# A change to a kernel

A Trainium2 kernel in raw Bass. Each change is traced through the code before it is run; then its result is given, and at the end why.

## The reference

~~~python
import numpy as np
import jax
import jax.numpy as jnp
def _softmax(x, axis=-1):
    return jax.nn.softmax(x, axis=axis)
def _gelu(x):
    return jax.nn.gelu(x, approximate=True)
def _silu(x):
    return jax.nn.silu(x)
def _sigmoid(x):
    return jax.nn.sigmoid(x)
def _layernorm(x, axis=-1, eps=1e-05):
    m = jnp.mean(x, axis=axis, keepdims=True)
    v = jnp.var(x, axis=axis, keepdims=True)
    return (x - m) / jnp.sqrt(v + eps)
def _scatter_add(tgt, idx, src, axis=0):
    return tgt.at[idx].add(src)
def _segment_sum(src, seg, n):
    return jax.ops.segment_sum(src, seg, n)
kernel_name = 'mk_cond_resid_d1_seqx_r2_b8e4bc'
def setup_inputs(seed: int=0):
    np.random.seed(seed)
    _w = jnp.asarray
    def _rec_inputs():
        import jax
        import jax.numpy as jnp
        _rk = jax.random.key(seed)
        x = 7.22e-05 + 1 * jax.random.normal(jax.random.fold_in(_rk, 1), (128, 128, 512), jnp.float32)
        _lenS = 128 - jax.random.randint(jax.random.fold_in(_rk, 7), (128,), 0, max(1, 128 // 4) + 1, jnp.int32)
        _lenS2 = 128 - jax.random.randint(jax.random.fold_in(_rk, 8), (128,), 0, max(1, 128 // 4) + 1, jnp.int32)
        cond_8 = jax.random.uniform(jax.random.fold_in(_rk, 11), (128, 8), jnp.float32, 0.0, 0.999837)
        return (x, cond_8)
    x, cond_8 = _rec_inputs()
    def _L0_cond_setup():
        import jax, jax.numpy as jnp
        import numpy as np
        key = jax.random.key(seed)
        k1, k2, k3, k4, k5 = jax.random.split(key, 5)
        B, N, T, O, G = (32, 128, 512, 512, 8)
        x = jax.random.normal(k1, (B, N, T), dtype=jnp.float32)
        y = jax.random.uniform(k2, (B, G), dtype=jnp.float32)
        weight = jax.random.normal(k3, (G, O, T), dtype=jnp.float32) * (1.0 / np.sqrt(T))
        mask = jax.random.uniform(k4, (O, T), dtype=jnp.float32)
        bias = jax.random.normal(k5, (O,), dtype=jnp.float32)
        return {'x': x, 'y': y, 'weight': weight, 'mask': mask, 'bias': bias}
    _L0_cond_all = _L0_cond_setup()
    _L0_cond_in = {k: v for k, v in _L0_cond_all.items() if k in ('weight', 'mask', 'bias')}
    del _L0_cond_all
    return {'x': x, 'cond_8': cond_8, 'L0_cond_weight': _L0_cond_in['weight'], 'L0_cond_mask': _L0_cond_in['mask'], 'L0_cond_bias': _L0_cond_in['bias']}
def reference(x, cond_8, L0_cond_weight, L0_cond_mask, L0_cond_bias):
    import jax
    import jax.numpy as jnp
    def _L0_cond_ref(x, y, weight, mask, bias):
        import jax, jax.numpy as jnp
        import numpy as np
        masked_w = weight * mask[None, :, :]
        w_bot = jnp.einsum('bg,got->bot', y, masked_w)
        return jnp.einsum('bnt,bot->bno', x, w_bot) + bias
    x = x + _L0_cond_ref(x, cond_8, L0_cond_weight, L0_cond_mask, L0_cond_bias)
    return x
_drawn_inputs = setup_inputs
def setup_inputs(seed=0):
    import zlib
    import numpy as np
    out = dict(_drawn_inputs(seed))
    spreads = {}
    factors = {}
    for name, (base, spread) in spreads.items():
        noise = np.random.default_rng([zlib.crc32(name.encode()), seed]).standard_normal(out[name].shape)
        drawn = base * np.exp(spread * noise) if base else spread * noise
        out[name] = jnp.asarray(drawn.astype(out[name].dtype))
    for name, factor in factors.items():
        out[name] = (out[name] * factor).astype(out[name].dtype)
    return out
~~~

## The kernel

This version passes the check below.

~~~python
import concourse.bass as bass
from concourse import mybir
from contextlib import ExitStack
P = 128
NB, NN, NT, NO, NG = 128, 128, 512, 512, 8
W = 32
SL = 256
SLICES = NO // SL
WINDOWS = NB // W
KT = NT // P
UNITS = WINDOWS * SLICES
GB = 2
GROUPS = W // GB
STEPS = UNITS * GROUPS
CO = 16
CS = SL // CO
BURSTS = UNITS * CS
TR = 32
TO = TR // NG
TILES = P // TR
BANK = 512
BANKS = 8
assert CS == GROUPS
XRING = 10
MASKN = 2
OUTB = 6
WARM = 7
HALF = CS // 2
EARLY = GROUPS // 2
SOON = 3
PIECES = [(0, _g, 0, HALF) for _g in range(EARLY)] + [(0, _g, HALF, CS) for _g in range(EARLY)]
PIECES += [(0, _g, 0, CS) for _g in range(EARLY, GROUPS)]
PIECES += [(_u, _g, 0, CS) for _u in range(1, UNITS) for _g in range(GROUPS)]
LAST = len(PIECES) - 1
DONE_WITH = {(_u, _g): _m for _m, (_u, _g, _, _) in enumerate(PIECES)}
def bursts_before(m):
    if m < EARLY:
        return {2: (8, 9), 4: (10, 11), 6: (12, 13), 7: (14, 15)}.get(m, ())
    n = m - EARLY
    if n == 0:
        return (CS,)
    return () if n % 2 else tuple(b for b in (n + CS - 1, n + CS) if b < BURSTS)
AHEAD = {1, 3, 5, 7, 8, 10, 12, 14}
OWN_X = 2 * EARLY + GROUPS - EARLY
X_LEAD = 4
TAKEN = [(_b, _j) for _b in range(HALF) for _j in range(TILES)]
for _m in range(LAST + 1):
    TAKEN += [(_b, _j) for _b in bursts_before(_m) for _j in range(TILES)] + [(_m, None)]
TAKEN.append((LAST + 1, None))
BANK_OF = {_key: _i for _i, _key in enumerate(TAKEN)}
def on_vector(b, j):
    return j == 3 or j == 1 and b not in BY_VECTOR[:3]
def parts_of(b):
    if b % CS < CS - 1 and b != HALF - 1:
        return tuple((j, 0, GROUPS) for j in range(TILES))
    return tuple((j, at, end) for at, end in ((0, SOON), (SOON, GROUPS)) for j in range(TILES))
BY_VECTOR = (0, 1, 3, 7)
BY_POOL = tuple(_c for _c in range(CS) if _c not in BY_VECTOR)
DONE, _count = {}, [0, 0]
for _b in range(BURSTS):
    for _j, _, _g in parts_of(_b):
        _count[on_vector(_b, _j)] += 1
        DONE[_b, _j, _g] = _count[on_vector(_b, _j)]
LAST_UNIT = (WINDOWS - 1) * GROUPS
LOAD_W_AT = {LAST_UNIT - GROUPS + 14 + _c: _c for _c in range(0, CS, 2)}
def cond_resid_kernel(nc: bass.Bass, x, xn, w, mask, bias, yblk, eye, out):
    fp32 = mybir.dt.float32
    bf16 = mybir.dt.bfloat16
    ALU = mybir.AluOpType
    ACT = mybir.ActivationFunctionType
    ctx = ExitStack()
    with ctx:
        def sb(name, shape, dt):
            return ctx.enter_context(nc.sbuf_tensor(name, shape, dt))
        def sem(name):
            return ctx.enter_context(nc.semaphore(name))
        wbot = sb("wbot", [P, CS * GROUPS * KT * GB * CO], fp32)
        sums = wbot[:, :].rearrange("p (i q k h o) -> p i q k h o", i=CS, q=GROUPS, k=KT, h=GB)
        wm = sb("wm", [P, CS, NT], fp32)
        xs = sb("xs", [P, XRING, GB, KT, NN], fp32)
        staged = sb("staged", [P, OUTB, BANK], fp32)
        mask_sb = sb("mask_sb", [P, MASKN, NT], fp32)
        bias_sb = sb("bias_sb", [P, NO], fp32)
        y_sb = sb("y_sb", [P, WINDOWS, W * TO], fp32)
        eye_sb = sb("eye_sb", [P, P // CO + 1, P], bf16)
        ones_sb = eye_sb[:, P // CO, :]
        first_mask = xs[:, 2:2 + CS // 2, :, :, :].rearrange("p a b k n -> p (a b) (k n)")
        zeros = staged[:, 0, :].bitcast(bf16)
        ps = [ctx.enter_context(nc.psum_tensor(f"ps{i}", [P, BANK], fp32)) for i in range(BANKS)]
        s_zeros = sem("s_zeros")
        s_y = sem("s_y")
        s_y_rest = sem("s_y_rest")
        s_blank = sem("s_blank")
        s_eye = sem("s_eye")
        s_bias = sem("s_bias")
        s_w = [sem(f"s_w{i}") for i in range(CS)]
        s_mask = [sem(f"s_mask{i}") for i in range(CS)]
        s_mul_v = sem("s_mul_v")
        s_mul_p = sem("s_mul_p")
        s_x = [sem(f"s_x{i}") for i in range(XRING)]
        s_xn = [sem(f"s_xn{i}") for i in range(OUTB)]
        s_xb = sem("s_xb")
        s_s1 = sem("s_s1")
        s_ev_v = sem("s_ev_v")
        s_ev_a = sem("s_ev_a")
        s_s2 = sem("s_s2")
        s_o = sem("s_o")
        s_out = [sem(f"s_out{i}") for i in range(OUTB)]
        block = ctx.enter_context(nc.Block())
        def tile_ready(eng, b, j):
            eng.wait_ge(s_s1, b * TILES + j + 1)
            if b >= CS:
                u, c = divmod(b, CS)
                eng.wait_ge(s_s2, DONE_WITH[u - 1, c] + 1)
        def tile_place(b, j, first, end):
            u, c = divmod(b, CS)
            o = slice(j * TO, (j + 1) * TO)
            if u % 2:
                return sums[:, first:end, c, :, :, o].rearrange("p g k h o -> p (k h) g o")
            return sums[:, c, first:end, :, :, o].rearrange("p g k h o -> p (k h) g o")
        def tile_sums(b, j, first, end):
            return ps[BANK_OF[b, j] % BANKS][:, :].rearrange("p (a g o) -> p a g o", g=GROUPS, o=TO)[:, :, first:end, :]
        def tile_evicted(eng, b, j, end):
            eng.wait_ge(s_ev_v if on_vector(b, j) else s_ev_a, DONE[b, j, end])
        def masked(eng, s, c):
            if s == 0 and c in BY_VECTOR:
                eng.wait_ge(s_mul_v, BY_VECTOR.index(c) + 1)
            else:
                eng.wait_ge(s_mul_p, len(BY_POOL) + c + 1 if s else BY_POOL.index(c) + 1)
        def multiply_mask(eng, s, c):
            lead = LEAD[c] if s == 0 else c - c % 2
            eng.wait_ge(s_w[lead], 16 * (s + 1))
            eng.wait_ge(s_mask[lead], 16 * (s + 1))
            by = first_mask[:, c, :] if s == 0 else mask_sb[:, c % MASKN, :]
            return eng.tensor_tensor(wm[:, c, :], wm[:, c, :], by, ALU.mult)
        def rows_of(array, m):
            u, g, c, end = PIECES[m]
            return array[u * GROUPS + g, :, c * CO * GB:end * CO * GB]
        def staged_of(m):
            u, g, c, end = PIECES[m]
            return staged[:, m % OUTB, 0:(end - c) * CO * GB]
        def stored(eng, m):
            eng.wait_ge(s_out[m % OUTB], 16 * (m // OUTB + 1))
        @block.sync
        def _(eng):
            def load_w(s, c, count):
                if s:
                    eng.wait_ge(s_s1, ((WINDOWS * s - 1) * CS + c + count) * TILES)
                eng.dma_start(wm[:, c:c + count, :], w[s, :, c:c + count, :]).then_inc(s_w[c], 16)
                if s:
                    if c >= MASKN:
                        masked(eng, s, c - 1)
                    eng.dma_start(mask_sb[:, 0:count, :], mask[s, :, c:c + count, :]).then_inc(s_mask[c], 16)
                elif c:
                    eng.dma_start(first_mask[:, c:c + count, :], mask[s, :, c:c + count, :]).then_inc(s_mask[c], 16)
            def load_x(n):
                if n >= XRING:
                    eng.wait_ge(s_s2, DONE_WITH[divmod(n - XRING, GROUPS)] + 1)
                elif n >= 2:
                    masked(eng, 0, n * 2 - 4)
                    masked(eng, 0, n * 2 - 3)
                u, g = divmod(n, GROUPS)
                eng.dma_start(xs[:, n % XRING, :, :, :], x[u % WINDOWS * GROUPS + g]).then_inc(s_x[n % XRING], 16)
            def load_xn(m):
                stored(eng, m - OUTB)
                eng.dma_start(staged_of(m), rows_of(xn, m)).then_inc(s_xn[m % OUTB], 16)
            for c in range(HALF):
                load_w(0, c, 1)
            load_x(0)
            load_x(1)
            load_w(0, 8, 2)
            load_x(2)
            load_x(3)
            load_w(0, 10, 2)
            load_x(4)
            load_x(5)
            load_w(0, 12, 2)
            load_x(6)
            load_w(0, 14, 2)
            for n in range(7, XRING):
                load_x(n)
            for n in range(XRING, STEPS):
                load_x(n)
                if n in LOAD_W_AT:
                    load_w(1, LOAD_W_AT[n], 2)
                m = DONE_WITH[divmod(n - XRING, GROUPS)] + X_LEAD
                if m >= OWN_X:
                    load_xn(m)
            for m in range(DONE_WITH[divmod(STEPS - 1 - XRING, GROUPS)] + X_LEAD + 1, LAST + 1):
                load_xn(m)
        @block.scalar
        def _(eng):
            def evict(b):
                for j, first, end in parts_of(b):
                    if not on_vector(b, j):
                        tile_ready(eng, b, j)
                        eng.activation(tile_place(b, j, first, end), tile_sums(b, j, first, end),
                                       ACT.Copy).then_inc(s_ev_a, 1)
            def store_out(m):
                eng.wait_ge(s_o, m + 1)
                eng.dma_start(rows_of(out, m), staged_of(m)).then_inc(s_out[m % OUTB], 16)
            def store_last():
                for h in range(GB):
                    eng.wait_ge(s_o, LAST + h + 1)
                    eng.dma_start(out[STEPS - 1, :, h * SL:(h + 1) * SL],
                                  staged[:, LAST % OUTB, h * SL:(h + 1) * SL]).then_inc(s_out[LAST % OUTB], 16)
            eng.dma_start(y_sb[:, 0, :], yblk[0]).then_inc(s_y, 16)
            eng.dma_start(first_mask[:, 0, :], mask[0, :, 0, :]).then_inc(s_mask[0], 16)
            eng.wait_ge(s_blank, 1)
            for j in range(TILES):
                eng.dma_start(eye_sb[j * TR:j * TR + TO, :, :].rearrange("p v t -> p (v t)").bitcast(fp32),
                              eye[j]).then_inc(s_eye, 16)
            for b in range(HALF):
                evict(b)
                if b == HALF - 3:
                    eng.dma_start(bias_sb[:, :], bass.AP(tensor=bias.tensor, offset=bias.offset,
                                                         ap=[[0, P], [1, NO]])).then_inc(s_bias, 16)
            kept = 0
            for m in range(LAST + 1):
                if m == 5:
                    eng.dma_start(y_sb[:, 1:WINDOWS, :],
                                  yblk[1:WINDOWS].rearrange("w p c -> p w c")).then_inc(s_y_rest, 16)
                for i, b in enumerate(bursts_before(m)):
                    evict(b)
                    if i == 0:
                        for t in range(kept, m):
                            store_out(t)
                        kept = m
                if m - kept >= 2:
                    for t in range(kept, m):
                        store_out(t)
                    kept = m
            for t in range(kept, LAST):
                store_out(t)
            store_last()
            for i in range(OUTB):
                count = len(range(i, LAST + 1, OUTB)) + (GB - 1 if i == LAST % OUTB else 0)
                eng.wait_ge(s_out[i], 16 * count)
        @block.gpsimd
        def _(eng):
            eng.memset(eye_sb[:, :, :].rearrange("p v t -> p (v t)").bitcast(fp32), 0.0).then_inc(s_blank, 1)
            for s in range(SLICES):
                for c in range(CS) if s else BY_POOL:
                    multiply_mask(eng, s, c).then_inc(s_mul_p, 1)
        @block.vector
        def _(eng):
            def evict(b):
                for j, first, end in parts_of(b):
                    if on_vector(b, j):
                        tile_ready(eng, b, j)
                        eng.tensor_copy(tile_place(b, j, first, end), tile_sums(b, j, first, end)).then_inc(s_ev_v, 1)
            def bias_of(m):
                u, g, c, end = PIECES[m]
                o = u // WINDOWS * SL + c * CO
                width = (end - c) * CO
                return bias_sb[:, o:o + width].unsqueeze(1).to_broadcast([P, GB, width])
            def by_batch(at):
                return at.rearrange("p (b o) -> p b o", b=GB)
            def add_bias_to_x(m):
                slot = m % OUTB
                eng.wait_ge(s_xn[slot], 16 * len(range(m, OWN_X - 1, -OUTB)))
                eng.tensor_tensor(by_batch(staged_of(m)), by_batch(staged_of(m)), bias_of(m), ALU.add).then_inc(s_xb, 1)
            def add_sums(m):
                if m == 0:
                    eng.wait_ge(s_bias, 16)
                if m >= OWN_X:
                    eng.wait_ge(s_xb, m - OWN_X + 1)
                elif m >= OUTB:
                    stored(eng, m - OUTB)
                if m < LAST:
                    eng.wait_ge(s_s2, m + 1)
                    at = by_batch(staged_of(m))
                    total = ps[BANK_OF[m, None] % BANKS][:, 0:staged_of(m).shape[1]]
                    eng.tensor_tensor(at, by_batch(total), at if m >= OWN_X else bias_of(m), ALU.add).then_inc(s_o, 1)
                    return
                for h in range(GB):
                    at = staged_of(m)[:, h * SL:(h + 1) * SL]
                    eng.wait_ge(s_s2, m + h + 1)
                    eng.tensor_tensor(at, ps[BANK_OF[m + h, None] % BANKS][:, 0:SL], at, ALU.add).then_inc(s_o, 1)
            eng.memset(staged[:, 0, :], 0.0).then_inc(s_zeros, 1)
            multiply_mask(eng, 0, 0).then_inc(s_mul_v, 1)
            for b in range(HALF):
                if b + 1 in BY_VECTOR:
                    multiply_mask(eng, 0, b + 1).then_inc(s_mul_v, 1)
                evict(b)
            for m in range(LAST + 1):
                for b in bursts_before(m):
                    evict(b)
                if OWN_X <= m + 2 <= LAST:
                    add_bias_to_x(m + 2)
                add_sums(m)
        @block.tensor
        def _(eng):
            def room(key):
                i = BANK_OF[key]
                if i >= BANKS:
                    b, j = TAKEN[i - BANKS]
                    if j is None:
                        eng.wait_ge(s_o, b + 1)
                    else:
                        tile_evicted(eng, b, j, GROUPS)
                return ps[i % BANKS]
            def burst(b):
                u, c = divmod(b, CS)
                s, win = divmod(u, WINDOWS)
                own = s * SL // P + c * CO // P
                rows = [slice(j * TR, (j + 1) * TR) for j in range(TILES)]
                bank = [ps[BANK_OF[b, j] % BANKS] for j in range(TILES)]
                ahead, behind = b in AHEAD, u == 0 and b not in AHEAD
                others = [k for k in range(KT) if k != own]
                def add_x():
                    if b == 0:
                        eng.wait_ge(s_eye, 16 * TILES)
                    for j in range(TILES):
                        if ahead:
                            room((b, j))
                        ins = eng.matmul(bank[j][:, own * P:(own + 1) * P], eye_sb[rows[j], c % (P // CO), :],
                                         ones_sb[rows[j], :], start=ahead, stop=behind)
                        if behind:
                            ins.then_inc(s_s1, 1)
                if b == 0:
                    eng.wait_ge(s_y, 16)
                if b == CS:
                    eng.wait_ge(s_y_rest, 16)
                if win == 0:
                    masked(eng, s, c)
                if ahead:
                    add_x()
                for k in [own] + others if ahead else others + [own]:
                    for j in range(TILES):
                        if not ahead and k == others[0]:
                            room((b, j))
                        ins = eng.matmul(bank[j][:, k * P:(k + 1) * P], wm[rows[j], c, k * P:(k + 1) * P],
                                         y_sb[rows[j], win, :], start=not (ahead and k == own),
                                         stop=not (behind and k == own))
                        if not behind and k == (others[-1] if ahead else own):
                            ins.then_inc(s_s1, 1)
                if behind:
                    add_x()
            def piece(m):
                u, g, c, end = PIECES[m]
                n = u * GROUPS + g
                width = (end - c) * CO
                eng.wait_ge(s_x[n % XRING], 16 * (n // XRING + 1))
                if g in (0, SOON):
                    for j in range(TILES):
                        tile_evicted(eng, u * CS + end - 1, j, GROUPS if g else SOON)
                bank = room((m, None))
                for h in range(GB):
                    if m == LAST and h:
                        bank = room((m + h, None))
                    at_h = 0 if m == LAST else h * width
                    for k in range(KT):
                        at = sums[:, g, c:end, k, h, :] if u % 2 else sums[:, c:end, g, k, h, :]
                        ins = eng.matmul(bank[:, at_h:at_h + width], xs[:, n % XRING, h, k, :], at,
                                         start=(k == 0), stop=(k == KT - 1))
                    if m == LAST or h == GB - 1:
                        ins.then_inc(s_s2, 1)
            eng.wait_ge(s_zeros, 1)
            for _ in range(WARM):
                eng.matmul(ps[BANKS - 1][:, :], zeros[:, 0:P], zeros[:, 0:BANK], start=True, stop=True)
            for b in range(HALF):
                burst(b)
            for m in range(LAST + 1):
                for b in bursts_before(m):
                    burst(b)
                piece(m)
LEAD = {_c: _c if _c < HALF else _c - _c % 2 for _c in range(CS)}
def kernel(x, cond_8, L0_cond_weight, L0_cond_mask, L0_cond_bias):
    import numpy as np
    import concourse.bacc as bacc
    from concourse.bass_utils import run_bass_kernel_spmd
    fp32 = mybir.dt.float32
    nc = bacc.Bacc("TRN2", target_bir_lowering=False, num_devices=1, dynamic_dma_scratch_size=64)
    y = np.asarray(cond_8).T
    a = {
        "x": np.asarray(x).reshape(NB // GB, GB, NN, KT, P).transpose(0, 4, 1, 3, 2),
        "xn": np.asarray(x).reshape(NB // GB, GB, NN, SLICES, SL).transpose(3, 0, 2, 1, 4).reshape(STEPS, NN, GB * SL),
        "w": np.asarray(L0_cond_weight).reshape(NG, SLICES, CS, CO, NT).transpose(1, 3, 0, 2, 4)
        .reshape(SLICES, P, CS, NT),
        "mask": np.broadcast_to(np.asarray(L0_cond_mask).reshape(SLICES, CS, CO, 1, NT).transpose(0, 2, 3, 1, 4),
                                (SLICES, CO, NG, CS, NT)).reshape(SLICES, P, CS, NT),
        "bias": np.asarray(L0_cond_bias),
    }
    blocks = np.zeros((WINDOWS, CO, NG, GB, GROUPS, TO), y.dtype)
    for o in range(CO):
        blocks[:, o, :, :, :, o % TO] = y.reshape(NG, WINDOWS, GROUPS, GB).transpose(1, 0, 3, 2)
    a["yblk"] = blocks.reshape(WINDOWS, P, W * TO)
    eye = np.zeros((TILES, TO, P // CO + 1, P), np.uint16)
    for j in range(TILES):
        for o in range(TO):
            eye[j, o, P // CO, o::TO] = 0x3F80
            for v in range(P // CO):
                eye[j, o, v, v * CO + j * TO + o] = 0x3F80
    a["eye"] = eye.reshape(TILES, TO, (P // CO + 1) * P).view(np.float32)
    arrays, aps = {}, {}
    for name, v in a.items():
        arrays[f"in_{name}"] = v = np.ascontiguousarray(v)
        aps[name] = nc.dram_tensor(f"in_{name}", v.shape, mybir.dt.from_np(v.dtype), kind="ExternalInput").ap()
    out = nc.dram_tensor("out", (STEPS, NN, GB * SL), fp32, kind="ExternalOutput").ap()
    cond_resid_kernel(nc, aps["x"], aps["xn"], aps["w"], aps["mask"], aps["bias"], aps["yblk"], aps["eye"], out)
    r = run_bass_kernel_spmd(nc, [arrays], core_ids=[0])
    got = r.results[0]["out"].reshape(SLICES, NB // GB, NN, GB, SL)
    full = np.ascontiguousarray(got.transpose(1, 3, 2, 0, 4)).reshape(NB, NN, NO)
    first = got[0, :EARLY].reshape(EARLY, NN, 2, GB, SL // 2).transpose(0, 3, 1, 2, 4)
    full[:EARLY * GB, :, :SL] = first.reshape(EARLY * GB, NN, SL)
    return full
~~~

## The check

Each version is built for the chip and then run in the instruction-level simulator with its race detector on. The run must end, and the outputs must be finite and agree with the reference within bounds. A version can fail by a data race, a semaphore race, a deadlock, NaN or inf, wrong values, a read of memory that it has not written, or a refusal by the build. The simulator fills memory that was never written with NaN and refuses most reads of bytes that still belong to an earlier tile.

## Change 1, to the kernel above

~~~diff
--- before.py
+++ after.py
@@ -27,42 +27,60 @@
 WARM = 7
 HALF = CS // 2
 EARLY = GROUPS // 2
-SOON = 3
 PIECES = [(0, _g, 0, HALF) for _g in range(EARLY)] + [(0, _g, HALF, CS) for _g in range(EARLY)]
 PIECES += [(0, _g, 0, CS) for _g in range(EARLY, GROUPS)]
 PIECES += [(_u, _g, 0, CS) for _u in range(1, UNITS) for _g in range(GROUPS)]
 LAST = len(PIECES) - 1
+ENDING = ((0, 0, SL), (1, 0, SL // 2), (1, SL // 2, SL))
 DONE_WITH = {(_u, _g): _m for _m, (_u, _g, _, _) in enumerate(PIECES)}
-def bursts_before(m):
-    if m < EARLY:
-        return {2: (8, 9), 4: (10, 11), 6: (12, 13), 7: (14, 15)}.get(m, ())
-    n = m - EARLY
-    if n == 0:
-        return (CS,)
-    return () if n % 2 else tuple(b for b in (n + CS - 1, n + CS) if b < BURSTS)
+PAIRS = (LAST + 1) // 2
+def bursts_in(p):
+    if p < EARLY // 2:
+        return {0: ((2, 8, 0, KT),),
+                1: ((0, 9, 0, 2), (1, 9, 2, KT), (2, 10, 0, KT)),
+                2: ((0, 11, 0, KT), (1, 12, 0, KT), (2, 13, 0, KT)),
+                3: ((0, 14, 0, KT), (2, 15, 0, KT))}[p]
+    b = 2 * p + 2 * CS - 26
+    if p == EARLY // 2 or b >= BURSTS:
+        return ()
+    if halved(p):
+        return ((1, b, 0, KT), (2, b + 1, 0, KT))
+    return ((0, b, 0, 2), (1, b, 2, KT), (2, b + 1, 0, KT))
+def halved(p):
+    u, g, _, _ = PIECES[2 * p]
+    return u > 0 and g == 0
+IN_PAIR = [bursts_in(_p) for _p in range(PAIRS)]
+PLAIN = 2 * (1 + max(_p for _p in range(PAIRS) if IN_PAIR[_p]))
+IN_PAIR_OF = {_b: _p for _p in range(PAIRS) for _, _b, _, _ in IN_PAIR[_p]}
+SOON = 2
+def bursts_of(p):
+    return sorted({b for _, b, _, _ in IN_PAIR[p]})
+def done_at(m):
+    return TILES * (m // 2 + 1) if m < PLAIN else TILES * PLAIN // 2 + m - PLAIN + 1
 AHEAD = {1, 3, 5, 7, 8, 10, 12, 14}
 OWN_X = 2 * EARLY + GROUPS - EARLY
-X_LEAD = 4
-TAKEN = [(_b, _j) for _b in range(HALF) for _j in range(TILES)]
-for _m in range(LAST + 1):
-    TAKEN += [(_b, _j) for _b in bursts_before(_m) for _j in range(TILES)] + [(_m, None)]
-TAKEN.append((LAST + 1, None))
-BANK_OF = {_key: _i for _i, _key in enumerate(TAKEN)}
+USED = [[], []]
+for _b in range(HALF):
+    USED[_b % 2].append(("burst", _b))
+for _p in range(PLAIN // 2):
+    USED[_p % 2].append(("pair", _p))
+    USED[1 - _p % 2] += [("burst", _b) for _b in bursts_of(_p)]
+FORMER = {_key: (_used[_i - 1] if _i else None) for _used in USED for _i, _key in enumerate(_used)}
 def on_vector(b, j):
-    return j == 3 or j == 1 and b not in BY_VECTOR[:3]
+    return j == 3 or j == 1 and b not in BY_VECTOR[:2]
 def parts_of(b):
     if b % CS < CS - 1 and b != HALF - 1:
         return tuple((j, 0, GROUPS) for j in range(TILES))
     return tuple((j, at, end) for at, end in ((0, SOON), (SOON, GROUPS)) for j in range(TILES))
-BY_VECTOR = (0, 1, 3, 7)
+BY_VECTOR = (0, 1, 3)
 BY_POOL = tuple(_c for _c in range(CS) if _c not in BY_VECTOR)
 DONE, _count = {}, [0, 0]
 for _b in range(BURSTS):
     for _j, _, _g in parts_of(_b):
         _count[on_vector(_b, _j)] += 1
         DONE[_b, _j, _g] = _count[on_vector(_b, _j)]
-LAST_UNIT = (WINDOWS - 1) * GROUPS
-LOAD_W_AT = {LAST_UNIT - GROUPS + 14 + _c: _c for _c in range(0, CS, 2)}
+SLICE_END = EARLY // 2 + WINDOWS * GROUPS // 2
+LOAD_W_AT = {SLICE_END - GROUPS + 2 + _c // 2 * 3 // 2: _c for _c in range(0, CS, 2)}
 def cond_resid_kernel(nc: bass.Bass, x, xn, w, mask, bias, yblk, eye, out):
     fp32 = mybir.dt.float32
     bf16 = mybir.dt.bfloat16
@@ -86,7 +104,7 @@
         ones_sb = eye_sb[:, P // CO, :]
         first_mask = xs[:, 2:2 + CS // 2, :, :, :].rearrange("p a b k n -> p (a b) (k n)")
         zeros = staged[:, 0, :].bitcast(bf16)
-        ps = [ctx.enter_context(nc.psum_tensor(f"ps{i}", [P, BANK], fp32)) for i in range(BANKS)]
+        ps = ctx.enter_context(nc.psum_tensor("ps", [P, BANKS, BANK], fp32))
         s_zeros = sem("s_zeros")
         s_y = sem("s_y")
         s_y_rest = sem("s_y_rest")
@@ -111,7 +129,10 @@
             eng.wait_ge(s_s1, b * TILES + j + 1)
             if b >= CS:
                 u, c = divmod(b, CS)
-                eng.wait_ge(s_s2, DONE_WITH[u - 1, c] + 1)
+                eng.wait_ge(s_s2, done_at(DONE_WITH[u - 1, c]))
+        def bank_of(b, j):
+            p = IN_PAIR_OF.get(b)
+            return (b % 2 if p is None else 1 - p % 2) * TILES + j
         def tile_place(b, j, first, end):
             u, c = divmod(b, CS)
             o = slice(j * TO, (j + 1) * TO)
@@ -119,7 +140,7 @@
                 return sums[:, first:end, c, :, :, o].rearrange("p g k h o -> p (k h) g o")
             return sums[:, c, first:end, :, :, o].rearrange("p g k h o -> p (k h) g o")
         def tile_sums(b, j, first, end):
-            return ps[BANK_OF[b, j] % BANKS][:, :].rearrange("p (a g o) -> p a g o", g=GROUPS, o=TO)[:, :, first:end, :]
+            return ps[:, bank_of(b, j), :].rearrange("p (a g o) -> p a g o", g=GROUPS, o=TO)[:, :, first:end, :]
         def tile_evicted(eng, b, j, end):
             eng.wait_ge(s_ev_v if on_vector(b, j) else s_ev_a, DONE[b, j, end])
         def masked(eng, s, c):
@@ -133,6 +154,8 @@
             eng.wait_ge(s_mask[lead], 16 * (s + 1))
             by = first_mask[:, c, :] if s == 0 else mask_sb[:, c % MASKN, :]
             return eng.tensor_tensor(wm[:, c, :], wm[:, c, :], by, ALU.mult)
+        def plain_bank(m):
+            return (m - PLAIN + PLAIN // 2 * TILES) % BANKS
         def rows_of(array, m):
             u, g, c, end = PIECES[m]
             return array[u * GROUPS + g, :, c * CO * GB:end * CO * GB]
@@ -155,7 +178,7 @@
                     eng.dma_start(first_mask[:, c:c + count, :], mask[s, :, c:c + count, :]).then_inc(s_mask[c], 16)
             def load_x(n):
                 if n >= XRING:
-                    eng.wait_ge(s_s2, DONE_WITH[divmod(n - XRING, GROUPS)] + 1)
+                    eng.wait_ge(s_s2, done_at(DONE_WITH[divmod(n - XRING, GROUPS)]))
                 elif n >= 2:
                     masked(eng, 0, n * 2 - 4)
                     masked(eng, 0, n * 2 - 3)
@@ -176,17 +199,20 @@
             load_x(5)
             load_w(0, 12, 2)
             load_x(6)
+            load_x(7)
             load_w(0, 14, 2)
-            for n in range(7, XRING):
+            for n in range(8, XRING):
                 load_x(n)
-            for n in range(XRING, STEPS):
+            for n in range(XRING, STEPS, 2):
+                m = DONE_WITH[divmod(n - XRING, GROUPS)]
+                if m + 4 >= OWN_X:
+                    load_xn(m + 4)
+                    load_xn(m + 5)
                 load_x(n)
-                if n in LOAD_W_AT:
-                    load_w(1, LOAD_W_AT[n], 2)
-                m = DONE_WITH[divmod(n - XRING, GROUPS)] + X_LEAD
-                if m >= OWN_X:
-                    load_xn(m)
-            for m in range(DONE_WITH[divmod(STEPS - 1 - XRING, GROUPS)] + X_LEAD + 1, LAST + 1):
+                load_x(n + 1)
+                if m // 2 in LOAD_W_AT:
+                    load_w(1, LOAD_W_AT[m // 2], 2)
+            for m in range(DONE_WITH[divmod(STEPS - XRING, GROUPS)] + 4, LAST + 1):
                 load_xn(m)
         @block.scalar
         def _(eng):
@@ -200,10 +226,10 @@
                 eng.wait_ge(s_o, m + 1)
                 eng.dma_start(rows_of(out, m), staged_of(m)).then_inc(s_out[m % OUTB], 16)
             def store_last():
-                for h in range(GB):
-                    eng.wait_ge(s_o, LAST + h + 1)
-                    eng.dma_start(out[STEPS - 1, :, h * SL:(h + 1) * SL],
-                                  staged[:, LAST % OUTB, h * SL:(h + 1) * SL]).then_inc(s_out[LAST % OUTB], 16)
+                for i, (h, o, end) in enumerate(ENDING):
+                    eng.wait_ge(s_o, LAST + i + 1)
+                    eng.dma_start(out[STEPS - 1, :, h * SL + o:h * SL + end],
+                                  staged[:, LAST % OUTB, h * SL + o:h * SL + end]).then_inc(s_out[LAST % OUTB], 16)
             eng.dma_start(y_sb[:, 0, :], yblk[0]).then_inc(s_y, 16)
             eng.dma_start(first_mask[:, 0, :], mask[0, :, 0, :]).then_inc(s_mask[0], 16)
             eng.wait_ge(s_blank, 1)
@@ -215,26 +241,20 @@
                 if b == HALF - 3:
                     eng.dma_start(bias_sb[:, :], bass.AP(tensor=bias.tensor, offset=bias.offset,
                                                          ap=[[0, P], [1, NO]])).then_inc(s_bias, 16)
-            kept = 0
-            for m in range(LAST + 1):
-                if m == 5:
+            for p in range(PLAIN // 2 + 1):
+                if p == 2:
                     eng.dma_start(y_sb[:, 1:WINDOWS, :],
                                   yblk[1:WINDOWS].rearrange("w p c -> p w c")).then_inc(s_y_rest, 16)
-                for i, b in enumerate(bursts_before(m)):
+                if p:
+                    store_out(2 * p - 2)
+                    store_out(2 * p - 1)
+                for b in bursts_of(p):
                     evict(b)
-                    if i == 0:
-                        for t in range(kept, m):
-                            store_out(t)
-                        kept = m
-                if m - kept >= 2:
-                    for t in range(kept, m):
-                        store_out(t)
-                    kept = m
-            for t in range(kept, LAST):
-                store_out(t)
+            for m in range(PLAIN, LAST):
+                store_out(m)
             store_last()
             for i in range(OUTB):
-                count = len(range(i, LAST + 1, OUTB)) + (GB - 1 if i == LAST % OUTB else 0)
+                count = len(range(i, LAST + 1, OUTB)) + (len(ENDING) - 1 if i == LAST % OUTB else 0)
                 eng.wait_ge(s_out[i], 16 * count)
         @block.gpsimd
         def _(eng):
@@ -268,103 +288,157 @@
                 elif m >= OUTB:
                     stored(eng, m - OUTB)
                 if m < LAST:
-                    eng.wait_ge(s_s2, m + 1)
+                    eng.wait_ge(s_s2, done_at(m))
                     at = by_batch(staged_of(m))
-                    total = ps[BANK_OF[m, None] % BANKS][:, 0:staged_of(m).shape[1]]
-                    eng.tensor_tensor(at, by_batch(total), at if m >= OWN_X else bias_of(m), ALU.add).then_inc(s_o, 1)
+                    if m < PLAIN:
+                        bank = m // 2 % 2 * TILES + m % 2 * GB
+                        total = ps[:, bank:bank + GB, 0:at.shape[2]]
+                    else:
+                        total = by_batch(ps[:, plain_bank(m), :])
+                    eng.tensor_tensor(at, total, at if m >= OWN_X else bias_of(m), ALU.add).then_inc(s_o, 1)
                     return
-                for h in range(GB):
-                    at = staged_of(m)[:, h * SL:(h + 1) * SL]
-                    eng.wait_ge(s_s2, m + h + 1)
-                    eng.tensor_tensor(at, ps[BANK_OF[m + h, None] % BANKS][:, 0:SL], at, ALU.add).then_inc(s_o, 1)
+                for i, (h, o, end) in enumerate(ENDING):
+                    at = staged_of(m)[:, h * SL + o:h * SL + end]
+                    eng.wait_ge(s_s2, done_at(m + i))
+                    eng.tensor_tensor(at, ps[:, plain_bank(m + i), 0:end - o], at, ALU.add).then_inc(s_o, 1)
             eng.memset(staged[:, 0, :], 0.0).then_inc(s_zeros, 1)
             multiply_mask(eng, 0, 0).then_inc(s_mul_v, 1)
             for b in range(HALF):
                 if b + 1 in BY_VECTOR:
                     multiply_mask(eng, 0, b + 1).then_inc(s_mul_v, 1)
                 evict(b)
-            for m in range(LAST + 1):
-                for b in bursts_before(m):
+            for p in range(PLAIN // 2 + 1):
+                if p:
+                    add_sums(2 * p - 2)
+                    add_sums(2 * p - 1)
+                bursts = bursts_of(p)
+                for b in bursts[:1]:
                     evict(b)
-                if OWN_X <= m + 2 <= LAST:
+                for m in (2 * p, 2 * p + 1):
+                    if m >= OWN_X:
+                        add_bias_to_x(m)
+                for b in bursts[1:]:
+                    evict(b)
+            for m in range(PLAIN, LAST + 1):
+                if m + 2 <= LAST:
                     add_bias_to_x(m + 2)
                 add_sums(m)
         @block.tensor
         def _(eng):
-            def room(key):
-                i = BANK_OF[key]
-                if i >= BANKS:
-                    b, j = TAKEN[i - BANKS]
-                    if j is None:
-                        eng.wait_ge(s_o, b + 1)
-                    else:
-                        tile_evicted(eng, b, j, GROUPS)
-                return ps[i % BANKS]
-            def burst(b):
+            def room(key, j):
+                former = FORMER[key]
+                if former is None:
+                    return
+                kind, at = former
+                if kind == "pair":
+                    eng.wait_ge(s_o, 2 * at + 2)
+                else:
+                    tile_evicted(eng, at, j, GROUPS)
+            def burst(b, step, end):
                 u, c = divmod(b, CS)
                 s, win = divmod(u, WINDOWS)
                 own = s * SL // P + c * CO // P
                 rows = [slice(j * TR, (j + 1) * TR) for j in range(TILES)]
-                bank = [ps[BANK_OF[b, j] % BANKS] for j in range(TILES)]
                 ahead, behind = b in AHEAD, u == 0 and b not in AHEAD
                 others = [k for k in range(KT) if k != own]
+                chunks = [own] + others if ahead else others + [own]
+                def at(j, k):
+                    return ps[:, bank_of(b, j), k * P:(k + 1) * P]
                 def add_x():
                     if b == 0:
                         eng.wait_ge(s_eye, 16 * TILES)
                     for j in range(TILES):
                         if ahead:
-                            room((b, j))
-                        ins = eng.matmul(bank[j][:, own * P:(own + 1) * P], eye_sb[rows[j], c % (P // CO), :],
+                            room(("burst", b), j)
+                        ins = eng.matmul(at(j, own), eye_sb[rows[j], c % (P // CO), :],
                                          ones_sb[rows[j], :], start=ahead, stop=behind)
                         if behind:
                             ins.then_inc(s_s1, 1)
-                if b == 0:
-                    eng.wait_ge(s_y, 16)
-                if b == CS:
-                    eng.wait_ge(s_y_rest, 16)
-                if win == 0:
-                    masked(eng, s, c)
-                if ahead:
-                    add_x()
-                for k in [own] + others if ahead else others + [own]:
+                if step == 0:
+                    if b == 0:
+                        eng.wait_ge(s_y, 16)
+                    if b == CS:
+                        eng.wait_ge(s_y_rest, 16)
+                    if win == 0:
+                        masked(eng, s, c)
+                    if ahead:
+                        add_x()
+                for k in chunks[step:end]:
                     for j in range(TILES):
-                        if not ahead and k == others[0]:
-                            room((b, j))
-                        ins = eng.matmul(bank[j][:, k * P:(k + 1) * P], wm[rows[j], c, k * P:(k + 1) * P],
+                        if not ahead and k == chunks[0]:
+                            room(("burst", b), j)
+                        ins = eng.matmul(at(j, k), wm[rows[j], c, k * P:(k + 1) * P],
                                          y_sb[rows[j], win, :], start=not (ahead and k == own),
                                          stop=not (behind and k == own))
-                        if not behind and k == (others[-1] if ahead else own):
+                        if not behind and k == chunks[-1]:
                             ins.then_inc(s_s1, 1)
-                if behind:
+                if end == KT and behind:
                     add_x()
-            def piece(m):
-                u, g, c, end = PIECES[m]
+            def group_ready(u, g, end):
                 n = u * GROUPS + g
-                width = (end - c) * CO
                 eng.wait_ge(s_x[n % XRING], 16 * (n // XRING + 1))
                 if g in (0, SOON):
+                    b = u * CS + end - 1
+                    soon = g == 0 and len(parts_of(b)) > TILES
                     for j in range(TILES):
-                        tile_evicted(eng, u * CS + end - 1, j, GROUPS if g else SOON)
-                bank = room((m, None))
-                for h in range(GB):
-                    if m == LAST and h:
-                        bank = room((m + h, None))
-                    at_h = 0 if m == LAST else h * width
+                        tile_evicted(eng, b, j, SOON if soon else GROUPS)
+            def turn(p, t, c, end, opening, closing, last):
+                u, g, first, _ = PIECES[2 * p]
+                cols = slice((c - first) * CO, (end - first) * CO)
+                for k in range(KT):
+                    for i in range(TILES):
+                        j = (i + t) % TILES
+                        rows = slice(j * TR, (j + 1) * TR)
+                        gi, h = g + i // GB, i % GB
+                        if opening and k == 0 and c == first:
+                            room(("pair", p), i)
+                        at = sums[rows, gi, c:end, k, h, :] if u % 2 else sums[rows, c:end, gi, k, h, :]
+                        ins = eng.matmul(ps[:, p % 2 * TILES + i, cols], xs[rows, (u * GROUPS + gi) % XRING, h, k, :], at,
+                                         start=opening and k == 0, stop=closing and k == KT - 1)
+                        if last and k == KT - 1:
+                            ins.then_inc(s_s2, 1)
+            def pair(p):
+                u, g, c, end = PIECES[2 * p]
+                first_end = HALF if halved(p) else end
+                group_ready(u, g, first_end)
+                group_ready(u, g + 1, first_end)
+                for t in range(TILES):
+                    turn(p, t, c, first_end, t == 0, t == TILES - 1, t == TILES - 1 and not halved(p))
+                    for at, b, step, to in IN_PAIR[p]:
+                        if at == t:
+                            burst(b, step, to)
+                if halved(p):
+                    group_ready(u, g, end)
+                    for i in range(TILES):
+                        turn(p, i + TILES - 1, first_end, end, i == 0, i == TILES - 1, i == TILES - 1)
+            def plain_room(m):
+                i = m - PLAIN
+                if i < TILES:
+                    tile_evicted(eng, BURSTS - 1, i, GROUPS)
+                else:
+                    eng.wait_ge(s_o, PLAIN if i < BANKS else m - BANKS + 1)
+                return ps[:, plain_bank(m), :]
+            def plain(m):
+                u, g, c, end = PIECES[m]
+                group_ready(u, g, end)
+                for i, (h, o, to) in enumerate(ENDING if m == LAST else ((0, 0, SL), (1, 0, SL))):
+                    if m == LAST or i == 0:
+                        bank = plain_room(m + i)
+                    at_o = 0 if m == LAST else h * SL
                     for k in range(KT):
-                        at = sums[:, g, c:end, k, h, :] if u % 2 else sums[:, c:end, g, k, h, :]
-                        ins = eng.matmul(bank[:, at_h:at_h + width], xs[:, n % XRING, h, k, :], at,
-                                         start=(k == 0), stop=(k == KT - 1))
+                        ins = eng.matmul(bank[:, at_o:at_o + to - o], xs[:, (u * GROUPS + g) % XRING, h, k, :],
+                                         sums[:, g, o // CO:to // CO, k, h, :], start=(k == 0), stop=(k == KT - 1))
                     if m == LAST or h == GB - 1:
                         ins.then_inc(s_s2, 1)
             eng.wait_ge(s_zeros, 1)
             for _ in range(WARM):
-                eng.matmul(ps[BANKS - 1][:, :], zeros[:, 0:P], zeros[:, 0:BANK], start=True, stop=True)
+                eng.matmul(ps[:, BANKS - 1, :], zeros[:, 0:P], zeros[:, 0:BANK], start=True, stop=True)
             for b in range(HALF):
-                burst(b)
-            for m in range(LAST + 1):
-                for b in bursts_before(m):
-                    burst(b)
-                piece(m)
+                burst(b, 0, KT)
+            for p in range(PLAIN // 2):
+                pair(p)
+            for m in range(PLAIN, LAST + 1):
+                plain(m)
 LEAD = {_c: _c if _c < HALF else _c - _c % 2 for _c in range(CS)}
 def kernel(x, cond_8, L0_cond_weight, L0_cond_mask, L0_cond_bias):
     import numpy as np
~~~

### Trace

1. Hunks in order.
- Constants: `bursts_in`, `halved`, `IN_PAIR`, `PLAIN`, `done_at`, `USED`/`FORMER` replace `TAKEN`/`BANK_OF`; `SOON` 2; `BY_VECTOR` (0,1,3); new `LOAD_W_AT`.
- `ps` becomes one [128,8,512] tensor.
- `tile_ready` and `load_x` wait `s_s2` via `done_at`; `bank_of`, `plain_bank` are new.
- Sync: loads go in pairs, `load_xn` first.
- Scalar: stores per pair, `ENDING` in three parts.
- Vector: `add_sums` reads two banks; new order.
- Tensor: `turn`/`pair` run row-tiled matmuls into four banks; `plain` handles the tail.

2. Constants. PIECES = 8+8+8+112 = 136, LAST 135, PAIRS 68, OWN_X 24. For p≥4, b = 2p+6: p=4 is empty, p=5 gives 16,17, p=60 gives 126,127, p=61 is empty. PLAIN = 122. For u≥1, piece m = 16u+8+g. `halved` pairs are p = 8u+4, with b = 16u+14, 16u+15. At p=12 these are 30 and 31, the last bursts of unit 1, whose first pieces pair 12 itself computes. At p=60 (u=7), pieces 120 and 121, bursts 126 and 127. Bursts keep ascending order, so `s_s1` and `DONE` hold. `s_s2` rises 4 per pair, to 244 at p=60, and `done_at(122)` = 245.

3. Do in-place evictions overwrite `sums` that are still unread? Burst (u,c) writes the slab that piece (u-1, g=c) reads, and waits `done_at(DONE_WITH[u-1,c])`. Burst 16 (pair 5): DONE_WITH[0,0] = 8, pair 4, value 20. Burst 17: also pair 4. Burst 30 (pair 12): DONE_WITH[0,14] = 22, pair 11. In general b sits one pair after its reader, and the wait value is that pair's full count of 4.

4. Does `group_ready` cover the reads? Pair 12, first half: `end` = 8 gives b = 23, issued in pair 8. `parts_of(23)` has 4 parts, so `soon` is false and the wait is for GROUPS. Second half: b = 31 has eight parts, and SOON = 2 covers groups 0 and 1. Pair 13 has g = 2 = SOON and waits for GROUPS. Early pair 0: b = 7, SOON. Pair 1: GROUPS. Pair 4: b = 15. In burst 23 tile 1 is on vector and earlier tiles share those queues, which are FIFO per the Trainium skill, "PSUM — Partial Sum Buffer".

5. Bank reuse. USED[0] = bursts 0,2,4,6, pair 0, bursts 9,10, pair 2, bursts 14,15, pair 4, bursts 16,17, and so on. USED[1] = 1,3,5,7,8, pair 1, 11,12,13, pair 3, pair 5. A burst after a pair waits `s_o ≥ 2*at+2`, and a pair after a burst waits `tile_evicted(at, i, GROUPS)` per bank. Vector iteration p runs `add_sums(2p-2)`, which needs pair p-1, and then evicts the bursts of p. No cycle arises. The second half of a halved pair reopens with `start` after the first half closed. Clearing the bits leaves the data of columns 0:128 intact.

6. Row tiles on one bank. In `turn`, bank i takes row tile `j = (i + t) % TILES`. Within a turn each bank has a single row tile. Across turns it changes: turn 0 ends with k=3 writing bank 1 from tile 1, and turn 1 begins with bank 0 from tile 1, then bank 1 from tile 2. The Trainium skill, "PSUM — Partial Sum Buffer", says different row tiles must not access one bank at once and software must synchronise them. Is there a wait between turns? `turn` holds only `room` at the opening, and increments only when `last`. Pair 0: no burst after t=0 or t=1. Bank 0 is written by tile 0 (k=3, i=0) and four matmuls later by tile 1, with nothing waiting on a tensor semaphore.

7. Does queue order close step 6? The Trainium skill, "TensorE: Matmul & The Clock Gate", states matmuls start and end in program order, while different row tiles overlap. The writer of bank 0 in turn 1 uses tile 1. It follows tile 1's k=3 write to bank 1, which was issued after tile 0's last write to bank 0, and so ends after it. Likewise bank 1 by tile 2 follows tile 2's write to bank 2, and bank 2 by tile 3 follows tile 3's write to bank 3. Bank 3 is different: turn 0 ends with i=3, tile 3, and turn 1 writes bank 3 with tile 0 as its fourth matmul. Tile 0's previous matmul is i=0 of turn 0, earlier than tile 3's write. Only three matmuls on tiles 1, 2 and 3 lie between. The third is on tile 3 itself, behind the bank 3 write in the same rows, and tile 0's write starts after it. The rotation therefore places a same-tile matmul between each handover. Whether that counts as completion, the Trainium skill does not say outright. No semaphore backs it. The half boundary uses t = 3 twice, so there is no handover there.

8. Sync against the ring. For n=10, m = DONE_WITH[0,0] = 8; `load_xn` starts at m+4 ≥ 24, m=20 (n=22): pieces 24 and 25 wait `stored(18)`, `stored(19)`. Scalar stores those at iteration 10. Last trip: n=126, m = piece(116) = 7·16+8+4 = 124, loads 128 and 129. The tail starts at piece(118)+4 = 130, so every piece is loaded once. Pair p needs x n = 2p-8 and 2p-7, loaded at trip m = n-10+8 = 2p-10, which waits on pair p-5, well ahead.

9. Slice-1 weights. SLICE_END = 36, keys 22 + (c/2·3//2) = 22,23,25,26,28,29,31,32. c=0 waits `s_s1 ≥ (48+2)·4`, burst 49, in pair 21. At m=44 the trip precedes x for pair 28, so there is no block. c=14 waits for burst 63 (pair 28), and is used by burst 78 (pair 36). The trip m=64 loads x n=66, 67, used by pair 37, before the weights. Burst 64 (pair 29) needs c=0, loaded long before. `masked(s, c-1)` protects `mask_sb`. The pool order 2,4,5,6,7,8,… and `load_x(7)` waiting on masks 10 and 11 follow `load_w(0,10,2)`.

10. Vector staging. `add_bias_to_x(24)` at p=12 waits `s_xn`. The loop's p=61 biases 122 and 123, and the tail covers 124 to 135, so the `s_xb` order is preserved. For m<24 the two-bank read [P,2,width] matches `by_batch`, with one PSUM input.

11. Tail banks. `plain_bank(122)` = 244 % 8 = 4. Banks 4–7 held bursts 126 and 127 (pair 60, set 1), and `tile_evicted(127, i)` guards them. i = 4..7 use banks 0–3 and wait `s_o ≥ 122`. Later ones wait `s_o ≥ m-7`. ENDING uses indices 135–137, with `s_s2` and `s_o` each raised three times. Columns `o // CO:to // CO` = 0:8 and 8:16 match the odd-unit layout of u=7. The first full-array matmuls follow pair 60's last row-tiled turns in different banks.

12. Weighing. Semaphore counts, bank ownership and values close in steps 2–5 and 8–11. The riskiest new access is the row-tile handover on one bank between turns (steps 6–7), with no semaphore. It is closed only by `j = (i + t) % TILES`, which puts a matmul of the earlier tile between the two writes, together with the in-order start of matmuls. The forecast is a pass, with a PSUM conflict as the likeliest failure.

Verdict before the run: it passes the check (chance of passing: 62 in 100).

### Result

The version failed with a data race.

~~~text
PsumBankConflict: PSUM bank conflict (core 0): PE WRITE(ps) and the earlier PE WRITE(ps) both use PSUM bank 0, partitions 0-31, and nothing orders them: the earlier instruction is PE instruction #180 and engine PE is only synchronized with PE instructions through #167. PSUM collision: two Tensor Engine matmuls from different row tiles (stationary operands at SBUF partitions 0 and 32, tiling mode 32x128) write the same PSUM bank quadrant (partitions 0-127 and 0-127) without ordering. The PE array runs different row tiles of one tiling mode concurrently; on trn2 this is NRT error 1004 (PSUM_COLLISION) at 4 or more fp32 columns per matmul and silently wrong sums at 1-2 columns.
Prior Instruction I-3416 :  PE Matmult out=[dt.float32@ps_set:[[4096, 128], [1, 128]]] in=[dt.float32@wbot_set+96:[[32768, 32], [2048, 8], [1, 16]], dt.float32@xs_set+384:[[10240, 32], [1, 128]]] start_tensor_calc=False stop_tensor_calc=False tile_size=(32, 128) tile_position=(0, 0) 
Current Instruction I-3420 :  PE Matmult out=[dt.float32@ps_set:[[4096, 128], [1, 128]]] in=[dt.float32@wbot_set+1048576:[[32768, 32], [2048, 8], [1, 16]], dt.float32@xs_set+327680:[[10240, 32], [1, 128]]] start_tensor_calc=False stop_tensor_calc=False tile_size=(32, 128) tile_position=(32, 0) 
~~~

## Trying a fix

Step 6 found this fault and step 7 wrongly waived it. I-3416 is turn 0's `k` 3 write from row tile 0; I-3420 is turn 1's `k` 0 write from row tile 32. Both use bank 0, but PE is synchronized only through #167, short of #180. Each bank handover needs a completion wait.

~~~diff
--- before.py
+++ after.py
@@ -123,4 +123,5 @@
         s_ev_a = sem("s_ev_a")
         s_s2 = sem("s_s2")
+        s_turn = [sem(f"s_turn{i}") for i in range(TILES)]
         s_o = sem("s_o")
         s_out = [sem(f"s_out{i}") for i in range(OUTB)]
@@ -383,4 +384,5 @@
                     for j in range(TILES):
                         tile_evicted(eng, b, j, SOON if soon else GROUPS)
+            handed = [0] * TILES
             def turn(p, t, c, end, opening, closing, last):
                 u, g, first, _ = PIECES[2 * p]
@@ -393,7 +395,12 @@
                         if opening and k == 0 and c == first:
                             room(("pair", p), i)
+                        if not opening and k == 0:
+                            eng.wait_ge(s_turn[i], handed[i])
                         at = sums[rows, gi, c:end, k, h, :] if u % 2 else sums[rows, c:end, gi, k, h, :]
                         ins = eng.matmul(ps[:, p % 2 * TILES + i, cols], xs[rows, (u * GROUPS + gi) % XRING, h, k, :], at,
                                          start=opening and k == 0, stop=closing and k == KT - 1)
+                        if not closing and k == KT - 1:
+                            ins.then_inc(s_turn[i], 1)
+                            handed[i] += 1
                         if last and k == KT - 1:
                             ins.then_inc(s_s2, 1)
~~~

Every non-opening turn now waits, bank by bank, for the previous row tile's last matmul. Every such wait follows its increment, so it cannot deadlock. A halved pair reopens with the same row tile and needs no handover. Each new semaphore reaches 61·3 + 7·3 = 204, and `last` implies `closing`, so no matmul gets two increments. The four added semaphores fit. The remaining risk is another fault later in the run, since the first stopped it in pair 0. Chance of passing: 84 in 100.

The patched version passed the check.

The pass confirms the missing handover wait as the fault; the patched version was not run on a chip. The patch cures it: each bank's next row tile waits for completion of the previous tile's last matmul there. It gives up the overlap of two row tiles on one bank across a turn's end, and keeps the rest of the change. The reopening of a halved pair keeps the same row tile per bank, so no other handover needs mending.

## Why change 1 failed

The rule comes from the PSUM page cited in step 6: different row tiles must not write one bank at once, and software must order them. Before the change `burst` gave each tile its own bank and `piece` used all 128 rows, so no bank passed between row tiles within a sum.

A chip is exposed too: that page reports error 1004 for such writes at 4 or more fp32 columns, and these have 128. Whether this pair overlaps on a chip is not run.

The trace in hindsight. Step 6 found the exact pair: "Bank 0 is written by tile 0 (k=3, i=0) and four matmuls later by tile 1, with nothing waiting on a tensor semaphore."

Step 7 dismissed it: "The rotation therefore places a same-tile matmul between each handover." It assumed, without checking, that a matmul starts only after the previous one on its row tile has finished writing. In-order starts and in-order ends do not give that. The TensorE page cited in step 7 says one matmul's drain overlaps the next one's fill.

Step 7 itself noted "No semaphore backs it", and step 12 still called the handover "closed". Step 12 also said the rotation "puts a matmul of the earlier tile between the two writes". That fails for bank 0: between its two writes lie tiles 1, 2 and 3, and no matmul of tile 0. For banks 1 to 3 such a matmul does lie between, but it is no completion wait. The printed code showed the gap: `turn` increments only under `if last and k == KT - 1`, and its one wait, `room`, runs only when `opening`.

To carry over. When a change makes matmuls from different row tiles of one tiling mode write the same PSUM bank and quadrant in turn, look at each handover for an explicit drain or a wait on a semaphore raised by the earlier tile's last matmul to that bank, by a matmul issued after it, or by an instruction that is itself ordered after that last matmul's completion, as an eviction is. Program order and matmuls issued in between do not replace that wait or drain.
